# A change to a kernel

A Trainium2 kernel in raw Bass. Each change is traced through the code before it is run; then its result is given, and at the end why.

## The inputs

From the reference program:

~~~python
kernel_name = 'mk_adj_preln_d4_adj_256_8a90e8'
~~~

The reference program's inputs, by name, type and shape:

~~~text
x: float32 [2708, 256]
adj: float32 [2708, 2708]
L0_gnn_W: float32 [256, 256]
L0_gnn_a: float32 [512, 1]
L0_gnn_w_ih: float32 [768, 256]
L0_gnn_w_hh: float32 [768, 256]
L0_gnn_b_ih: float32 [768]
L0_gnn_b_hh: float32 [768]
L1_gnn_W: float32 [256, 256]
L2_gnn_W1: float32 [64, 256]
L2_gnn_W2: float32 [64, 64]
L2_gnn_W3: float32 [64, 256]
L2_gnn_U1: float32 [2, 256, 256]
L2_gnn_U2: float32 [2, 256, 256]
L2_gnn_ln_g: float32 [256]
L2_gnn_ln_b: float32 [256]
L3_gnn_W1: float32 [256, 32]
L3_gnn_W2: float32 [32, 256, 256]
L3_gnn_b: float32 [32, 256]
~~~

## The kernel

This version passes the check below. Parts that the changes do not touch are left out, as marked.

~~~python
import math
import concourse.bass as bass
from concourse import mybir
from contextlib import ExitStack
F32 = mybir.dt.float32
F16 = mybir.dt.float16
BF16 = mybir.dt.bfloat16
F8 = mybir.dt.float8e4
I32 = mybir.dt.int32
ALU = mybir.AluOpType
ACT = mybir.ActivationFunctionType
AX = mybir.AxisListType
N, D = 2708, 256
T = -(-N // 128)
NP = T * 128
DA = 64
K3 = 32
BANK = 512
CB = BANK // 128
CHUNKS = [(b, min(CB, T - b)) for b in range(0, T, CB)]
NCH = len(CHUNKS)
LCH = [(c, min(BANK, N - c)) for c in range(0, N, BANK)]
# ... lines 23 to 39 left out
W3C = K3 * D // BANK
# ... lines 41 to 67 left out
    def __init__(self, eng, sem, base=0):
        self.eng, self.sem, self.base, self.n = eng, sem, base, 0
# ... lines 70 to 75 left out
        self.eng, self.sem, self.n = eng, sem, 0
# ... lines 77 to 80 left out
    def after(self, k=None):
        self.eng.wait_ge(self.sem, k or self.n)
def reuse(eng, sem, t, per=1, buffers=2):
    if not (isinstance(t, int) and t < buffers):
        eng.wait_ge(sem, t * per + (1 - buffers) * per)
def moved(eng, sem, t, k):
    eng.wait_ge(sem[k], t * 8 + (16 - 8 * k))
def reuse_moved(eng, sem, t, k):
    if not (isinstance(t, int) and t < 2):
        eng.wait_ge(sem[k], t * 8 - 8 * k)
def cols(a, t, width=D, off=0, n=None):
    return a[:, bass.ds(t * width + off, n or width)]
# ... lines 93 to 96 left out
class Core:
    def __init__(self, nc, ctx):
# ... lines 99 to 106 left out
        self.onesh = sb("onesh", [128, 1], F16)
        self.deg = sb("deg", [128, T])
# ... lines 109 to 112 left out
        self.bank = [ctx.enter_context(nc.psum_tensor(f"bank{b}", [128, BANK], F32)) for b in range(8)]
# ... lines 114 to 116 left out
    def fence(self, eng):
        eng.sem_inc(self.fences[eng], 1)
def constants(core, x):
    nc = core.nc
    with nc.cleanup_on_exit(), ExitStack() as ctx:
# ... lines 122 to 130 left out
        def _(pool):
# ... lines 132 to 134 left out
            pool.memset(core.onesh[:], 1.0)
# ... lines 136 to 147 left out
def layernorm(core, name, src, relu=True, parts=False, scale_rows=None, affine=None, x_kept=None, weights=None,
              counted=0, loading=False):
    nc, X, H, HL = core.nc, core.X, core.H, core.HL
    with nc.cleanup_on_exit(), ExitStack() as ctx:
        sem = {k: nc.alloc_semaphore(f"{name}_{k}")
               for k in ("stats_done", "aggregated", "var_ready", "root_ready", "newton", "scales_ready",
                         "rows_done", "by_ready", "hi_done", "affine_loaded", "shifted", "affine_steps", "added",
                         "x_counted")}
# ... lines 156 to 176 left out
        def _(dve):
# ... lines 178 to 183 left out
            for n in range(LOADS):
                if loading:
                    dve.wait_ge(core.x_loaded[n], 16)
                for t in range(max(counted, T * n // LOADS), T * (n + 1) // LOADS):
                    dve.bn_stats(cols(stats, t, 6), cols(src, t)).then_inc(sem["stats_done"], 1)
            if counted < T:
                dve.wait_ge(sem["stats_done"], T - counted)
# ... lines 191 to 242 left out
def load_weight(sp, sem, dst, dram, rows=128):
    sp.dma_start(dst[:].rearrange("p (c n) -> p c n", n=dram.shape[1]),
                 dram.rearrange("(c p) n -> p c n", p=rows)).then_inc(sem, 16)
def transpose_parts(pe, ps, HL, t, idh):
    for c in range(2):
        pe.matmul(ps[:, c * 128:c * 128 + 128], hi(HL, t, c * 128, 128), idh[:], start=True, stop=False)
        last = pe.matmul(ps[:, c * 128:c * 128 + 128], lo(HL, t, c * 128, 128), idh[:],
                         start=False, stop=True)
    return last
def times_weight(pe, ps, xT, w, n=D, off=0, width=None, start=True, stop=True):
    width = width or n
    for c in range(2):
        last = pe.matmul(ps, xT[:, c * 128:c * 128 + 128], w[:, c * width + off:c * width + off + n],
                         start=start and c == 0, stop=stop and c == 1)
    return last
def attention_features(core, V, S, dB, dpB, dmin, W, a):
    nc, HL, idh = core.nc, core.HL, core.idh
    xt_bank, wh_bank = core.bank[0:2], core.bank[2:4]
    with nc.cleanup_on_exit(), ExitStack() as ctx:
        sem = lambda n: nc.alloc_semaphore(f"wh_{n}")
# ... lines 263 to 277 left out
        def _(pe):
            pe.wait_ge(loaded, 32)
            def transposes(t, k):
                reuse(pe, xT_ready, t)
                transpose_parts(pe, xt_bank[k], HL, t, idh).then_inc(xt_ready, 1)
# ... lines 283 to 288 left out
            for n, (b, m) in enumerate(CHUNKS):
                if n >= 2:
                    pe.wait_ge(dB_done, n - 1)
                for j in range(m):
                    last = pe.transpose(xt_bank[n % 2][:, j * 128:j * 128 + 128],
# ... lines 294 to 296 left out
        def _(act):
            def evacuate(t, k):
                reuse(act, wh_ready, t)
                act.wait_ge(xt_ready, t + 1)
                act.activation(xT[k][:], xt_bank[k][:, 0:D], ACT.Copy, scale=1 / SH).then_inc(xT_ready, 1)
            def rows(t, k):
                act.wait_ge(wh_ready, t + 1)
                act.activation(cols(V, t), wh_bank[k][:, 0:D], ACT.Copy).then_inc(rows_done, 1)
            pipelined(act, [(0, evacuate), (1, rows)])
            for n, (b, m) in enumerate(CHUNKS):
                act.wait_ge(stored, n + 1)
                act.activation(dB[:, b * 128:(b + m) * 128], xt_bank[n % 2][:, 0:m * 128],
                               ACT.Copy).then_inc(dB_done, 1)
        @block.vector
        def _(dve):
            dve.wait_ge(loaded, 32)
            def rest(t, k):
                ps = wh_bank[k][:, 0:D]
                reuse(dve, scored, t, 2)
                dve.wait_ge(rows_done, t + 1)
                for e in range(2):
                    dve.scalar_tensor_tensor(out=scr[:, e * D:e * D + D], in0=ps, scalar=1.0, in1=aB[:, e * D:e * D + D],
                                             op0=ALU.mult, op1=ALU.mult,
                                             accum_out=sd[:, 2 * k + e:2 * k + e + 1]).then_inc(scores, 1)
                dve.wait_ge(scores, t * 2 + 2)
                dve.tensor_copy(S[:, bass.ds(t, 1)], sd[:, 2 * k:2 * k + 1]).then_inc(scored, 1)
                dve.tensor_copy(dcol[:, bass.ds(t, 1)], sd[:, 2 * k + 1:2 * k + 2]).then_inc(scored, 1)
            pipelined(dve, [(0, rest)])
            dve.wait_ge(scored, 2 * T)
            dve.tensor_copy(rep[:].rearrange("p (t n) -> p t n", t=T),
                            dcol[:].unsqueeze(2).to_broadcast([128, T, 128])).then_inc(rep_ready, 1)
            dve.wait_ge(dB_done, NCH)
            c = Chain(dve, tail)
            c(dve.tensor_reduce(out=dmin[:], in_=dB[:, 0:N], op=ALU.min, axis=AX.X))
            c(dve.tensor_scalar(dmin[:], dmin[:], -1.0, None, ALU.add))
            dve.tensor_scalar(dpB[:], dB[:], dmin[:, 0:1], None, ALU.subtract)
def adjacency_times(pe, ps, a8, V, start=True):
    for j in range(T):
        for part in range(2):
            last = pe.matmul(ps, a8[:, j * 128:j * 128 + 128],
                             V[:, (2 * j + part) * D:(2 * j + part) * D + D],
                             start=start and j == 0 and part == 0, stop=j == T - 1 and part == 1)
    return last
def gat_gru(core, V, S, dpB, dmin, adj, adjT8, w_ih, w_hh, b_ih, b_hh):
    nc, X, H = core.nc, core.X, core.H
    p_bank, pv_bank, (a_bank, xt_bank, rz_bank, n_bank) = core.bank[0:2], core.bank[2:4], core.bank[4:8]
    PARTS = [T * n // NCH for n in range(NCH + 1)]
    with nc.cleanup_on_exit(), ExitStack() as ctx:
        sem = lambda n: nc.alloc_semaphore(f"gat_{n}")
        sb = lambda n, s, d=F32: core.sb(f"gat_{n}", s, d, ctx)
        loaded, bias_sum, padded = sem("loaded"), sem("bias_sum"), sem("padded")
        adj_loaded, a8_stored = ([sem(f"{n}{k}") for k in range(2)] for n in ("adj_loaded", "a8_stored"))
        masked, small, exp_done, merged, p_ready, rs_ready = (
            sem(n) for n in ("masked", "small", "exp_done", "merged", "p_ready", "rs_ready"))
        pT_ready, pT_done = sem("pT_ready"), sem("pT_done")
        aT_ready, a8_done, deg_ready, hc_ready = (sem(n) for n in ("aT_ready", "a8_done", "deg_ready", "hc_ready"))
        pv_ready, hp_ready, xt_ready, xT_ready, gates_ready, gates_read = (
            sem(n) for n in ("pv_ready", "hp_ready", "xt_ready", "xT_ready", "gates_ready", "gates_read"))
        w_high, w_low, xL_ready = (sem(n) for n in ("w_high", "w_low", "xL_ready"))
        counted = sem("counted")
        rz_done, reset_h, pre_n, n_done, gru_steps, updated = (
            sem(n) for n in ("rz_done", "reset_h", "pre_n", "n_done", "gru_steps", "updated"))
        weight_parts = [[sb(f"{n}{part}", [128, 6 * D], F16) for part in "HL"] for n in ("wih", "whh")]
        bi, bh = sb("bi", [128, 3 * D]), sb("bh", [128, 3 * D])
        A = [sb(f"A{k}", [128, NP]) for k in range(2)]
        P = [sb(f"P{k}", [128, NP]) for k in range(2)]
        E2 = sb("E2", [128, N])
        PT = [core.HL[:].bitcast(F32)[:, k * NP:(k + 1) * NP] for k in range(2)]
        a8 = [sb(f"a8{k}", [128, NP], F8) for k in range(2)]
        sm = sb("sm", [128, 16])
        rs = sb("rs", [128, 2])
        hp = [sb(f"hp{k}", [128, D]) for k in range(2)]
        hc = [sb(f"hc{k}", [128, D]) for k in range(2)]
        xH, xL = ([sb(f"x{part}{k}", [128, 2 * D], F16) for k in range(2)] for part in "HL")
        weights = [E2[:, 0:6 * D], P[1][:, 0:6 * D]]
        rz = [sb(f"rz{k}", [128, 2 * D]) for k in range(2)]
        hn = [sb(f"hn{k}", [128, D]) for k in range(2)]
        inn = [sb(f"in{k}", [128, D]) for k in range(2)]
        sk = lambda k, j: sm[:, 8 * k + j:8 * k + j + 1]
        block = ctx.enter_context(nc.Block())
        @block.sync
        def _(sp):
            load_weight(sp, loaded, weights[0], w_ih)
            load_weight(sp, loaded, weights[1], w_hh)
            sp.dma_start(bi[:], b_ih.partition_broadcast(128)).then_inc(loaded, 16)
            sp.dma_start(bh[:], b_hh.partition_broadcast(128)).then_inc(loaded, 16)
            def load(t, k):
                reuse(sp, p_ready, t)
                reuse(sp, aT_ready, t, NCH)
                sp.dma_start(A[k][:], adj[bass.ds(t * 128, 128), :]).then_inc(adj_loaded[k], 16)
            def store(t, k):
                sp.wait_ge(a8_done, t * NCH + NCH)
                sp.dma_start(adjT8[bass.ds(t * 128, 128), :], a8[k][:].bitcast(F16)).then_inc(a8_stored[k], 16)
            pipelined(sp, [(0, load), (1, store)])
# ... lines 391 to 401 left out
        def _(dve):
# ... lines 403 to 405 left out
            for i, (whole, (high, low)) in enumerate(zip(weights, weight_parts)):
                dve.wait_ge(w_high, i + 1)
                dve.scalar_tensor_tensor(out=low[:], in0=whole, scalar=SG, in1=high[:], op0=ALU.mult,
                                         op1=ALU.subtract).then_inc(w_low, 1)
            dve.wait_ge(w_low, 2)
            def mask(t, k):
                reuse(dve, pT_ready, t, NCH)
                moved(dve, adj_loaded, t, k)
                c = Chain(dve, small, t * 7)
                core.fence(dve)
                c(dve.tensor_copy(sk(k, 0), S[:, bass.ds(t, 1)]))
                core.fence(dve)
                c(dve.tensor_tensor_reduce(out=P[k][:, 0:N], in0=A[k][:, 0:N], in1=dpB[:, 0:N], scale=1.0,
                                           scalar=0.0, op0=ALU.mult, op1=ALU.max, accum_out=sk(k, 1)))
                c(dve.tensor_tensor(sk(k, 2), sk(k, 0), dmin[:, 0:1], ALU.add))
                c(dve.tensor_tensor(sk(k, 3), sk(k, 2), sk(k, 1), ALU.add))
                c(dve.scalar_tensor_tensor(out=sk(k, 4), in0=sk(k, 3), scalar=SLOPE, in1=sk(k, 3),
                                           op0=ALU.mult, op1=ALU.max))
                c(dve.tensor_tensor(sk(k, 5), sk(k, 2), sk(k, 4), ALU.subtract))
                c(dve.scalar_tensor_tensor(out=sk(k, 6), in0=sk(k, 2), scalar=SLOPE, in1=sk(k, 4),
                                           op0=ALU.mult, op1=ALU.subtract))
            def larger(t, k):
                dve.wait_ge(exp_done, t * 2 + 2)
                dve.tensor_tensor(P[k][:, 0:N], P[k][:, 0:N], E2[:], ALU.max).then_inc(merged, 1)
            def probabilities(t, k):
                dve.wait_ge(merged, t + 1)
                dve.scalar_tensor_tensor(out=P[k][:, 0:N], in0=P[k][:, 0:N], scalar=1.0, in1=A[k][:, 0:N],
                                         op0=ALU.mult, op1=ALU.mult, accum_out=sk(k, 7)).then_inc(p_ready, 1)
            def low_features(t, k):
                dve.wait_ge(xT_ready, t + 1)
                dve.tensor_tensor(xL[k][:], xt_bank[:], xH[k][:], ALU.subtract).then_inc(xL_ready, 1)
            def take_product(t, k):
                reuse(dve, xt_ready, t)
                dve.wait_ge(rs_ready, t + 1)
                dve.wait_ge(deg_ready, t + 1)
                dve.wait_ge(pv_ready, t + 1)
                dve.tensor_scalar(hp[k][:], pv_bank[k][:, 0:D], rs[:, k:k + 1], None,
                                  ALU.mult).then_inc(hp_ready, 1)
                dve.tensor_copy(core.deg[:, bass.ds(t, 1)], pv_bank[k][:, D:D + 1]).then_inc(hp_ready, 1)
            def row_scale(t, k):
                reuse(dve, hp_ready, t, 2)
                dve.wait_ge(p_ready, t + 1)
                dve.reciprocal(rs[:, k:k + 1], sk(k, 7)).then_inc(rs_ready, 1)
            def gates(t, k):
                reuse(dve, updated, t)
                dve.wait_ge(gates_ready, t + 1)
                dve.scalar_tensor_tensor(out=rz[k][:], in0=rz_bank[:], scalar=1 / SG, in1=bi[:, 0:2 * D], op0=ALU.mult,
                                         op1=ALU.add).then_inc(gates_read, 1)
                dve.scalar_tensor_tensor(out=inn[k][:], in0=n_bank[:, 0:D], scalar=1 / SG, in1=bi[:, 2 * D:], op0=ALU.mult,
                                         op1=ALU.add).then_inc(gates_read, 1)
                dve.scalar_tensor_tensor(out=hn[k][:], in0=n_bank[:, D:], scalar=1 / SG, in1=bh[:, 2 * D:], op0=ALU.mult,
                                         op1=ALU.add).then_inc(gates_read, 1)
            def candidate(t, k):
                dve.wait_ge(rz_done, t + 1)
                dve.scalar_tensor_tensor(out=hn[k][:], in0=rz[k][:, 0:D], scalar=1.0, in1=hn[k][:],
                                         op0=ALU.add, op1=ALU.mult).then_inc(reset_h, 1)
                dve.wait_ge(reset_h, t + 1)
                dve.scalar_tensor_tensor(out=inn[k][:], in0=hn[k][:], scalar=0.5, in1=inn[k][:],
                                         op0=ALU.mult, op1=ALU.add).then_inc(pre_n, 1)
            def update(t, k):
                dve.wait_ge(n_done, t + 1)
                c = Chain(dve, gru_steps, t * 3)
                c(dve.tensor_tensor(hn[k][:], cols(H, t), inn[k][:], ALU.subtract))
                c(dve.scalar_tensor_tensor(out=hn[k][:], in0=rz[k][:, D:], scalar=1.0, in1=hn[k][:],
                                           op0=ALU.add, op1=ALU.mult))
                c(dve.scalar_tensor_tensor(out=hn[k][:], in0=hn[k][:], scalar=0.5, in1=inn[k][:],
                                           op0=ALU.mult, op1=ALU.add))
                dve.tensor_tensor(cols(X, t), cols(X, t), hn[k][:], ALU.add).then_inc(updated, 1)
            def statistics(t, k):
                dve.wait_ge(updated, t + 1)
                dve.bn_stats(cols(core.stats, t, 6), cols(X, t)).then_inc(counted, 1)
            pipelined(dve, [(3, take_product), (0, mask), (1, row_scale), (7, statistics), (6, update), (4, gates),
                            (5, candidate), (0, larger), (3, low_features), (0, probabilities)])
        @block.scalar
        def _(act):
            act.wait_ge(loaded, 64)
            for whole, (high, _) in zip(weights, weight_parts):
                act.activation(high[:], whole, ACT.Copy, scale=SG).then_inc(w_high, 1)
            def gentle(t, k):
                reuse(act, merged, t, buffers=1)
                act.wait_ge(small, t * 7 + 7)
                act.activation(E2[:], P[k][:, 0:N], ACT.Exp, bias=sk(k, 6), scale=SLOPE).then_inc(exp_done, 1)
            def steep(t, k):
                act.wait_ge(exp_done, t * 2 + 1)
                act.activation(P[k][:, 0:N], P[k][:, 0:N], ACT.Exp, bias=sk(k, 5)).then_inc(exp_done, 1)
            def turned(t, k, n):
                b, m = CHUNKS[n]
                if n == 0:
                    reuse(act, pv_ready, t)
                act.wait_ge(pT_ready, t * NCH + n + 1)
                act.activation(PT[k][:, b * 128:(b + m) * 128], p_bank[n % 2][:, 0:m * 128],
                               ACT.Copy).then_inc(pT_done, 1)
            def adjacency(t, k, n):
                b, m = CHUNKS[n]
                if n == 0:
                    reuse(act, deg_ready, t)
                    reuse_moved(act, a8_stored, t, k)
                act.wait_ge(aT_ready, t * NCH + n + 1)
                core.fence(act)
                act.activation(a8[k][:, b * 128:(b + m) * 128], a_bank[:, 0:m * 128], ACT.Copy,
                               saturate=False).then_inc(a8_done, 1)
            def features(t, k):
                reuse(act, gates_ready, t)
                act.wait_ge(xt_ready, t + 1)
                act.activation(xH[k][:], xt_bank[:], ACT.Copy).then_inc(xT_ready, 1)
            def sigmoids(t, k):
                act.wait_ge(gates_read, t * 3 + 3)
                act.activation(rz[k][:], rz[k][:], ACT.Tanh, scale=0.5).then_inc(rz_done, 1)
            def tanh(t, k):
                act.wait_ge(pre_n, t + 1)
                act.activation(inn[k][:], inn[k][:], ACT.Tanh).then_inc(n_done, 1)
            copies = [[(1, lambda t, k, n=n: turned(t, k, n)), (0, lambda t, k, n=n: adjacency(t, k, n))]
                      for n in range(NCH)]
            pipelined(act, [*copies[0], *copies[1], (0, gentle), *copies[2], (0, steep), (3, features), *copies[3],
                            (4, sigmoids), *copies[4], (5, tanh), *copies[5]])
        @block.tensor
        def _(pe):
            pe.wait_ge(padded, 2)
            pe.wait_ge(loaded, 64)
            def transposes(t, k, n):
                b, m = CHUNKS[n]
                if n == 0:
                    pe.wait_ge(p_ready, t + 1)
                if not (isinstance(t, int) and t * NCH + n < 2):
                    pe.wait_ge(pT_done, t * NCH + n - 1)
                for j in range(m):
                    last = pe.transpose(p_bank[n % 2][:, j * 128:j * 128 + 128],
                                        P[k][:, (b + j) * 128:(b + j) * 128 + 128], core.idf[:])
                last.then_inc(pT_ready, 1)
            def adjacency(t, k, n):
                b, m = CHUNKS[n]
                upper = A[k][:].bitcast(BF16).rearrange("p (n h) -> p n h", h=2)[:, :, 1]
                if n == 0:
                    moved(pe, adj_loaded, t, k)
                    core.fence(pe)
                if not (isinstance(t, int) and t * NCH + n < 1):
                    pe.wait_ge(a8_done, t * NCH + n)
                for j in range(m):
                    last = pe.matmul(a_bank[:, j * 128:j * 128 + 128],
                                     upper[:, (b + j) * 128:(b + j) * 128 + 128], core.idb[:], start=True, stop=True)
                last.then_inc(aT_ready, 1)
            def degree(t, k):
                reuse(pe, hp_ready, t, 2)
                pe.wait_ge(a8_done, t * NCH + NCH)
                core.fence(pe)
                for j in range(T):
                    last = pe.matmul(pv_bank[k][:, D:D + 1], a8[k][:, j * 128:j * 128 + 128], core.onesh[:],
                                     start=j == 0, stop=j == T - 1)
                last.then_inc(deg_ready, 1)
            def product(t, k, n):
                if n == 0:
                    pe.wait_ge(pT_done, t * NCH + NCH)
                    pe.wait_ge(deg_ready, t + 1)
                    core.fence(pe)
                ps = pv_bank[k][:, 0:D]
                for j in range(PARTS[n], PARTS[n + 1]):
                    blk = slice(j * 128, j * 128 + 128)
                    last = pe.matmul(ps, PT[k][:, blk], V[:, j * D:j * D + D], start=j == 0, stop=j == T - 1)
                if n == NCH - 1:
                    last.then_inc(pv_ready, 1)
            def features(t, k):
                reuse(pe, xL_ready, t, buffers=1)
                pe.wait_ge(hp_ready, t * 2 + 2)
                pe.wait_ge(hc_ready, t + 1)
                for j, a in enumerate((hp[k], hp[k], hc[k], hc[k])):
                    last = pe.transpose(xt_bank[:, j * 128:j * 128 + 128],
                                        a[:, j % 2 * 128:j % 2 * 128 + 128], core.idf[:])
                last.then_inc(xt_ready, 1)
            def gates(t, k):
                reuse(pe, gates_read, t, 3, buffers=1)
                pe.wait_ge(xL_ready, t + 1)
                core.fence(pe)
                def times_parts(ps, sources, n, off):
                    pairs = [(x[k][:, i * D:i * D + D], weight_parts[i][part]) for i in sources
                             for x, part in ((xH, 0), (xL, 0), (xH, 1))]
                    for m, (x, w) in enumerate(pairs):
                        last = times_weight(pe, ps, x, w, n, off, 3 * D, start=m == 0, stop=m == len(pairs) - 1)
                    return last
                times_parts(rz_bank[:], (0, 1), 2 * D, 0)
                times_parts(n_bank[:, 0:D], (0,), D, 2 * D)
                times_parts(n_bank[:, D:], (1,), D, 2 * D).then_inc(gates_ready, 1)
            rounds = [[(2, lambda t, k, n=n: product(t, k, n)), (1, lambda t, k, n=n: transposes(t, k, n)),
                       (0, lambda t, k, n=n: adjacency(t, k, n))] for n in range(NCH)]
            pipelined(pe, [*rounds[0], *rounds[1], (3, features), *rounds[2], *rounds[3], *rounds[4], *rounds[5],
                           (1, degree), (3, gates)])
def degrees(core):
    nc, deg = core.nc, core.deg
    with nc.cleanup_on_exit(), ExitStack() as ctx:
        root_ready, newton, step = (nc.alloc_semaphore(f"deg_{n}") for n in ("root", "newton", "step"))
        root, a, b = (core.sb(f"deg_{n}_sb", [128, T], F32, ctx) for n in ("root", "a", "b"))
        block = ctx.enter_context(nc.Block())
        @block.scalar
        def _(act):
            act.activation(root[:], deg[:], ACT.Sqrt).then_inc(root_ready, 1)
        @block.vector
        def _(dve):
            c = Chain(dve, step)
            c(dve.tensor_scalar(a[:], deg[:], 1.0, None, ALU.add))
            c(dve.reciprocal(core.rdeg1[:], a[:]))
            rsqrt_vector(dve, root_ready, newton, deg, core.dinv, root, a, b)
def gcn(core, adjT8, W, W2, split):
    nc, X, HL = core.nc, core.X, core.HL
    y_bank, t_bank, o_bank = core.bank[0:2], core.bank[2:4], core.bank[4:6]
    with nc.cleanup_on_exit(), ExitStack() as ctx:
        sem = lambda n: nc.alloc_semaphore(f"gcn_{n}")
# ... lines 611 to 615 left out
        w_hi, w_lo, counted = sem("w_hi"), sem("w_lo"), sem("counted")
# ... lines 617 to 619 left out
        a8 = [sb(f"a8{k}", [128, NP], F8) for k in range(2)]
# ... lines 621 to 623 left out
        def _(sp):
            load_weight(sp, loaded, Wsb, W)
            def load(t, k):
                reuse(sp, y_ready, t)
                sp.dma_start(a8[k][:].bitcast(F16), adjT8[bass.ds(t * 128, 128), :]).then_inc(a8_loaded[k], 16)
# ... lines 629 to 644 left out
        def _(pe):
            pe.wait_ge(loaded, 16)
            def product(t, k):
                reuse(pe, y_done, t)
                moved(pe, a8_loaded, t, k)
                core.fence(pe)
                adjacency_times(pe, y_bank[k][:, 0:D], a8[k], HL).then_inc(y_ready, 1)
# ... lines 652 to 664 left out
        def _(act):
            def evacuate(t, k):
                reuse(act, o_ready, t)
                act.wait_ge(yt_ready, t + 1)
                act.activation(yT[k][:], t_bank[k][:, 0:D], ACT.Copy, scale=1 / SH).then_inc(yT_ready, 1)
            def high(n, _):
                if n < PIECES:
# ... lines 672 to 674 left out
                    act.activation(halves[n % RAWS][:, 0:PIECE], raw[n % RAWS][:], ACT.Copy, scale=SW).then_inc(w_hi, 1)
            unrolled(act, [(1, evacuate), (1, high)])
        @block.vector
        def _(dve):
# ... lines 679 to 692 left out
            def statistics(t, k):
                dve.wait_ge(added, t + 1)
                dve.bn_stats(cols(core.stats, t, 6), cols(X, t)).then_inc(counted, 1)
            unrolled(dve, [(0, scale), (2, add), (3, statistics), (2, low)])
def keys(core, name, src, kH, kL, qHL, shape, W1, W2, W3, x_kept=None, pending=None):
    nc = core.nc
    t_bank, k_bank, q1_bank, q_bank, m_bank, g_bank = core.bank[0:2], *core.bank[2:7]
    s_bank = core.bank[0:4]
# ... lines 701 to 704 left out
    BATCH = BANK // MOMENT
    BATCHES = [(b, min(BATCH, T - b)) for b in range(0, T, BATCH)]
    with nc.cleanup_on_exit(), ExitStack() as ctx:
        sem = lambda n: nc.alloc_semaphore(f"{name}_{n}")
# ... lines 709 to 718 left out
        xT = [sb(f"xT{k}", [128, 2 * BANK]) for k in range(2)]
        q1 = [sb(f"q1{k}", [DA, BANK]) for k in range(2)]
# ... lines 721 to 753 left out
        def _(pe):
            def transposes(n):
                b, m = CHUNKS[n]
                for c in range(2):
                    if n >= 1:
                        pe.wait_ge(xT_ready, n * 2 - 1 + c)
                    for i in range(m):
                        ps = t_bank[c][:, i * 128:i * 128 + 128]
                        if plain:
                            last = pe.transpose(ps, cols(src, b + i, D, c * 128, 128), core.idf[:])
                        else:
                            pe.matmul(ps, hi(src, b + i, c * 128, 128), core.idh[:], start=True, stop=False)
                            last = pe.matmul(ps, lo(src, b + i, c * 128, 128), core.idh[:], start=False, stop=True)
                    last.then_inc(xt_ready, 1)
            def product(n):
# ... lines 769 to 772 left out
                for c in range(2):
                    last = pe.matmul(q1_bank[0:DA, 0:w], w1[:, c * DA:c * DA + DA], xT[k][:, c * BANK:c * BANK + w],
# ... lines 775 to 777 left out
                for i in range(m):
                    for c in range(2):
                        last = pe.matmul(m_bank[:, i * DA:i * DA + DA], xT[k][:, c * BANK + i * 128:c * BANK + i * 128 + 128],
# ... lines 781 to 783 left out
                for c in range(2):
                    last = pe.matmul(k_bank[:, 0:w], wk[:, c * 128:c * 128 + 128], xT[k][:, c * BANK:c * BANK + w],
# ... lines 786 to 802 left out
            for n in range(NCH + 1):
                if n < NCH:
# ... lines 805 to 808 left out
                if n < NCH:
                    product(n)
            pe.wait_ge(gram_done, 2)
            pe.wait_ge(q_done, NCH)
            pe.wait_ge(k_lo, NCH)
# ... lines 814 to 821 left out
        def _(act):
            def evacuate(n):
                k, (b, m) = n % 2, CHUNKS[n]
                for c in range(2):
# ... lines 826 to 828 left out
                    act.activation(xT[k][:, c * BANK:c * BANK + m * 128], t_bank[c][:, 0:m * 128], ACT.Copy,
                                   scale=1.0 if plain else 1 / SH).then_inc(xT_ready, 1)
            def first_product(n):
# ... lines 832 to 835 left out
                act.activation(q1[k][:, 0:m * 128], q1_bank[0:DA, 0:m * 128], ACT.Copy).then_inc(q1_done, 1)
            def rows(n):
# ... lines 838 to 843 left out
                act.activation(row[k][:, 0:whole * ROW].rearrange("p (t n) -> p t n", n=ROW)[:, :, 0:DA],
                               m_bank[:, 0:whole * DA].rearrange("p (t n) -> p t n", n=DA),
                               ACT.Copy).then_inc(row_done, 1)
# ... lines 847 to 850 left out
            def high(n):
                b, m = CHUNKS[n]
                act.wait_ge(k_ready, n + 1)
                act.activation(span(kH, b, m), k_bank[:, 0:m * 128], ACT.Copy, scale=SQ).then_inc(k_hi, 1)
            def query_high(n):
                b, m = CHUNKS[n]
                act.wait_ge(q_ready, n + 1)
                act.activation(span(qHL, b, m), q_bank[:, 0:m * 128], ACT.Copy, scale=SQ).then_inc(q_hi, 1)
            for n in range(NCH + 1):
                if n < NCH:
# ... lines 861 to 863 left out
                if n < NCH:
# ... lines 865 to 867 left out
            act.wait_ge(gram_ready, NCH)
            act.activation(gram[:, DA:], g_bank[0:DA, 0:DA + 1], ACT.Copy, scale=1 / N).then_inc(gram_done, 1)
            for n, (b, m) in enumerate(BATCHES):
                act.wait_ge(second_ready, n + 1)
                act.activation(scr[:, b * DA:(b + m) * DA].rearrange("p (t n) -> p t n", n=DA),
                               s_bank[n % 4][:, 0:m * MOMENT].rearrange("p (t n) -> p t n", n=MOMENT)[:, :, 0:DA],
                               ACT.Copy).then_inc(rows_copied, 1)
# ... lines 875 to 877 left out
        def _(dve):
# ... lines 879 to 896 left out
            for n in range(NCH + 1):
                if n > 0:
                    keep_query(n - 1)
                if n < NCH:
                    keep(n)
                if plain:
                    for t in range(n * T // (NCH + 1), (n + 1) * T // (NCH + 1)):
# ... lines 904 to 924 left out
def diffusion_step(core, name, srcA, srcF, dstA, dstF, kH, kL, qHL, shape, adjT8, U1, U2, pending, evals, aim, bins,
                   depth, spare=None, counted=0):
    nc, H = core.nc, core.H
    l_bank, p_bank, pvf_bank, xt_bank = core.bank[0:2], core.bank[2:5], core.bank[5:7], core.bank[7]
    centre, spread, top, rise = shape
    with nc.cleanup_on_exit(), ExitStack() as ctx:
        sem = lambda n: nc.alloc_semaphore(f"{name}_{n}")
# ... lines 932 to 952 left out
        a8 = [sb(f"a8{k}", [128, NP], F8) for k in range(2)]
# ... lines 954 to 983 left out
        def _(sp):
            load_weight(sp, loaded, u1, U1)
            load_weight(sp, loaded, u2, U2)
            def load(p, q):
                for j in range(2):
                    t = p * 2 + j
                    reuse(sp, pv_ready, t)
                    sp.dma_start(a8[j][:].bitcast(F16),
                                 adjT8[bass.ds(t * 128, 128), :]).then_inc(a8_loaded[j], 16)
            def store(p, q, j):
                t = p * 2 + j
                sp.wait_ge(u_added, t + 1)
                sp.dma_start(pending[bass.ds(t * 128, 128), :], z[j][:]).then_inc(z_stored[j], 16)
# ... lines 997 to 1003 left out
        def _(pool):
# ... lines 1005 to 1014 left out
            def begin_steps():
                core.fence(pool)
# ... lines 1017 to 1046 left out
            def newton(p, q, j, dst, goal, done):
# ... lines 1048 to 1052 left out
                core.fence(pool)
# ... lines 1054 to 1088 left out
        def _(pe):
# ... lines 1090 to 1092 left out
            def transposes(p, j, n):
                t, nb = p * 2 + j, len(p_bank)
# ... lines 1095 to 1097 left out
                if not (isinstance(t, int) and t * NCH + n < nb):
                    pe.wait_ge(pT_done, t * NCH + n + 1 - nb)
                for i in range(m):
                    last = pe.transpose(p_bank[n % nb][:, i * 128:i * 128 + 128],
                                        M[j][:, (b + i) * 128:(b + i) * 128 + 128], core.idf[:])
                last.then_inc(pT_ready, 1)
            def logits(p, q, j, n):
                t = p * 2 + j
                c, m = LCH[n]
                if not (isinstance(t, int) and t * NL + n < 2):
# ... lines 1108 to 1112 left out
            def neighbours(p, j, n):
                t = p * 2 + j
                ps = pvf_bank[j][:, D:]
                if n == 0:
                    moved(pe, a8_loaded, t, j)
                    reuse(pe, u_added, t)
                    core.fence(pe)
                    for part, ap in enumerate((hi, lo)):
                        pe.matmul(ps, core.idh[:], ap(srcF, t), start=part == 0, stop=False)
                for i in range(T * n // 3, T * (n + 1) // 3):
                    for part, ap in enumerate((hi, lo)):
                        pe.matmul(ps, a8[j][:, i * 128:i * 128 + 128], ap(srcF, i), start=False,
                                  stop=i == T - 1 and part == 1)
            def attend(p, j, n):
                t = p * 2 + j
                pe.wait_ge(pT_done, t * NCH + (NCH // 2 if n == 0 else NCH))
# ... lines 1129 to 1133 left out
            def turn(p, j):
# ... lines 1135 to 1137 left out
                for i, a in enumerate((va, va, vf, vf)):
                    last = pe.transpose(xt_bank[:, i * 128:i * 128 + 128],
# ... lines 1140 to 1146 left out
            def all_transposes(p, j):
                for n in range(NCH):
# ... lines 1149 to 1168 left out
        def _(act):
            act.wait_ge(loaded, 32)
            act.activation(u1[:], u1[:], ACT.Copy, scale=1 / SH).then_inc(scaled, 1)
            def turned(p, j, n):
# ... lines 1173 to 1176 left out
                act.wait_ge(pT_ready, t * NCH + n + 1)
                act.activation(PT[:, b * 128:(b + m) * 128], p_bank[n % len(p_bank)][:, 0:m * 128],
                               ACT.Copy).then_inc(pT_done, 1)
            def evacuate(p, q, j, n):
# ... lines 1181 to 1185 left out
                act.activation(rows_of(p, q, j)[:, c:c + m], l_bank[n % 2][:, 0:m], ACT.Copy,
                               scale=1 / (SQ * SQ)).then_inc(l_done, 1)
            def exponentials(p, q, j):
# ... lines 1189 to 1191 left out
                act.activation(at(nm, q, j), e8[:, 0:1], ACT.Copy, scale=-1.0).then_inc(neg_max, 1)
# ... lines 1193 to 1198 left out
            def sums(p, q, j, r, S, which=(0, 1)):
                t = p * 2 + j
                for i in which:
                    func, a = ((ACT.Relu, under), (ACT.Sign, signs))[i]
                    n = 2 * r + i
                    if not (isinstance(t, int) and t == 0 and n == 0):
                        act.wait_ge(summed, t * 2 * evals + n)
                        core.fence(act)
                    act.activation(junk[:].bitcast(F8), rows_of(p, q, j)[:, 0:N], func, bias=S[q][:, j:j + 1], scale=-1.0,
                                   saturate=False, accum_out=at(a, q, j)).then_inc(summed, 1)
            def first_relu(p, q, j):
# ... lines 1210 to 1213 left out
                core.fence(act)
# ... lines 1215 to 1224 left out
            def second_sums(p, q, j):
                t = p * 2 + j
                act.wait_ge(aimed, t + 1)
                core.fence(act)
                sums(p, q, j, 1, second)
            def products(p, j):
                t = p * 2 + j
                act.wait_ge(taken, t * 2 + 2)
                if dstA is not None:
                    core.fence(act)
                    act.activation(cols(dstA, t), va[:], ACT.Copy).then_inc(v_hi, 1)
                    act.activation(hi(dstF, t), vf[:], ACT.Copy).then_inc(v_hi, 1)
                act.wait_ge(vt_ready, t + 1)
                act.activation(vT[:], xt_bank[:], ACT.Copy).then_inc(vT_ready, 1)
            def rows_turned(p, j):
                for n in range(NCH):
# ... lines 1241 to 1262 left out
        def _(dve):
            def steps(sem):
                core.fence(dve)
# ... lines 1266 to 1271 left out
            def take(p, q, j):
# ... lines 1273 to 1278 left out
                core.fence(dve)
# ... lines 1280 to 1283 left out
            def finish(p, j):
# ... lines 1285 to 1292 left out
                else:
                    if not (isinstance(p, int) and p == 0):
                        dve.wait_ge(z_stored[j], p * 16)
                    core.fence(dve)
                    dve.tensor_scalar(z[j][:], pvf_bank[j][:, 0:D], 1.0, None, ALU.mult).then_inc(u_added, 1)
            def largest(p, q, j):
                dve.wait_ge(l_done, (p * 2 + j) * NL + NL)
                core.fence(dve)
# ... lines 1301 to 1362 left out
            def keep(p, q, j):
                if not (isinstance(p, int) and p == 0):
                    dve.wait_ge(pT_ready, (p * 2 + j) * NCH - NCH)
# ... lines 1366 to 1504 left out
            def settle(p, q):
                valid = rows if isinstance(p, int) and p == T // 2 - 1 else None
                verify(q, valid)
                with dve.If(raised(1) > 0):
                    again(p, q, valid)
                    core.fence(dve)
                with dve.If(raised(0) > 0):
                    for j in range(2):
                        with dve.If(raised(2 + j) > 0):
                            first_ties(p, q, j)
                            with dve.If(raised(4 + j) > 0):
                                general(p, q, j)
                dve.sem_clear(search)
                c = Chain(dve, search)
                c(dve.scalar_tensor_tensor(out=need[:], in0=of(Z, q), scalar=1e-12, in1=kept[:],
                                           op0=ALU.mult, op1=ALU.max))
                dve.reciprocal(of(recips, q), need[:]).then_inc(p_ready, 1)
                dve.wait_ge(p_ready, p + 1)
            dve.wait_ge(padded, 22)
            dve.memset(flags[:], 0.0).then_inc(flag, 1)
            dve.wait_ge(flag, 1)
            take_1 = (3, lambda p, q: take(p, q, 1))
            finish_1 = (3, lambda p, q: finish(p, 1))
            take_0 = (2, lambda p, q: take(p, q, 0))
            finish_0 = (2, lambda p, q: finish(p, 0))
            largest_0, largest_1 = (0, lambda p, q: largest(p, q, 0)), (0, lambda p, q: largest(p, q, 1))
            below_0, below_1 = (1, lambda p, q: below(p, q, 0)), (1, lambda p, q: below(p, q, 1))
            sort = (1, lambda p, q: threshold(q, answer[q], (0, 1)))
            sort_0, sort_1 = ((1, lambda p, q, j=j: threshold(q, answer[q], (j,))) for j in range(2))
            keep_0, keep_1 = (1, lambda p, q: keep(p, q, 0)), (1, lambda p, q: keep(p, q, 1))
            check = (1, settle)
            def statistics(p, q):
                if p == T // 2 - 1:
                    for t in range(counted):
                        if t % 2 == 0:
                            dve.wait_ge(u_added, t + 1)
                        dve.bn_stats(cols(core.stats, t, 6), cols(H, t)).then_inc(h_counted, 1)
            if evals == 1:
                in_order(dve, [take_1, below_0, largest_0, below_1, finish_1,
                                take_0, sort, keep_0, largest_1, keep_1, finish_0, check], T // 2)
            else:
                in_order(dve, [take_1, largest_0, below_0, sort_0, finish_1, keep_0,
                                (2, statistics), take_0, largest_1, below_1, sort_1, finish_0, keep_1, check], T // 2)
def filters(core, X3, W1, parts_in, weights_loaded, b):
    nc, H, HL = core.nc, core.H, core.HL
    xt_bank, n_bank, w_bank = core.bank[0:2], core.bank[2:4], core.bank[4:8]
    wh, wl = parts_in[:, 0:2 * KF], parts_in[:, 2 * KF:4 * KF]
    with nc.cleanup_on_exit(), ExitStack() as ctx:
        sem = lambda n: nc.alloc_semaphore(f"fil_{n}")
        sb = lambda n, s, d=F32: core.sb(f"fil_{n}", s, d, ctx)
        loaded = sem("loaded")
        xt_ready, xT_ready, xT_lo, node_ready, node_done, nb_ready, nb_done = (
            sem(n) for n in ("xt_ready", "xT_ready", "xT_lo", "node_ready", "node_done", "nb_ready", "nb_done"))
        hw_ready, weighted, scaled, x_hi, x_lo = (
            sem(n) for n in ("hw_ready", "weighted", "scaled", "x_hi", "x_lo"))
        w1, bsb = sb("w1", [128, 2 * K3]), sb("b", [K3, D])
        xT = [sb(f"xT{k}", [128, D]) for k in range(2)]
        xTh = [sb(f"xTh{k}", [128, D], F16) for k in range(2)]
        xTl = [sb(f"xTl{k}", [128, D], F16) for k in range(2)]
        node = [sb(f"node{k}", [128, K3]) for k in range(2)]
        nodeT = [sb(f"nodeT{k}", [K3, 128]) for k in range(2)]
        acc = [sb(f"acc{k}", [128, D]) for k in range(2)]
        block = ctx.enter_context(nc.Block())
        @block.sync
        def _(sp):
            load_weight(sp, loaded, w1, W1)
            sp.dma_start(bsb[:], b).then_inc(loaded, 16)
            sp.wait_ge(loaded, 32)
        @block.vector
        def _(dve):
            def lows(t, k):
                reuse(dve, hw_ready, t, W3C)
                dve.wait_ge(xT_ready, t * 2 + 2)
                dve.tensor_tensor(xTl[k][:], xt_bank[k][:, 0:D], xTh[k][:], ALU.subtract).then_inc(xT_lo, 1)
            def weigh(t, k):
# ... lines 1580 to 1582 left out
                for n in range(K3):
                    ps = w_bank[n // 2 % 4][:, n % 2 * D:n % 2 * D + D]
                    if n % 2 == 0:
                        dve.wait_ge(hw_ready, t * W3C + n // 2 + 1)
                    if n == 0:
                        c(dve.tensor_scalar(acc[k][:], ps, node[k][:, 0:1], None, ALU.mult))
                    else:
                        c(dve.scalar_tensor_tensor(out=acc[k][:], in0=ps, scalar=node[k][:, n:n + 1],
# ... lines 1591 to 1595 left out
            def bias(t, k):
                dve.wait_ge(nb_ready, t + 1)
                dve.tensor_scalar(cols(H, t), n_bank[k][:, D:], 1.0, None, ALU.mult).then_inc(nb_done, 1)
            pipelined(dve, [(2, bias), (2, weigh), (3, low), (0, lows)])
        @block.scalar
        def _(act):
            def features(t, k):
                reuse(act, hw_ready, t, W3C)
                act.wait_ge(xt_ready, t + 1)
                act.activation(xT[k][:], xt_bank[k][:, 0:D], ACT.Copy, scale=1 / SH).then_inc(xT_ready, 1)
                act.activation(xTh[k][:], xt_bank[k][:, 0:D], ACT.Copy).then_inc(xT_ready, 1)
            def nodes(t, k):
                reuse(act, scaled, t)
                act.wait_ge(node_ready, t + 1)
                act.activation(node[k][:], n_bank[k][:, 0:K3], ACT.Copy).then_inc(node_done, 1)
                act.activation(nodeT[k][:], n_bank[k][0:K3, 128:256], ACT.Copy).then_inc(node_done, 1)
            def high(t, k):
                act.wait_ge(scaled, t + 1)
                core.fence(act)
                act.activation(hi(X3, t), acc[k][:], ACT.Copy).then_inc(x_hi, 1)
            pipelined(act, [(0, features), (1, nodes), (2, high)])
        @block.tensor
        def _(pe):
            pe.wait_ge(loaded, 32)
            def transposes(t, k):
                reuse(pe, xT_lo, t)
                transpose_parts(pe, xt_bank[k], HL, t, core.idh).then_inc(xt_ready, 1)
            def nodes(t, k):
                reuse(pe, nb_done, t)
                pe.wait_ge(xT_ready, t * 2 + 2)
                times_weight(pe, n_bank[k][:, 0:K3], xT[k], w1, K3)
                for c in range(2):
                    last = pe.matmul(n_bank[k][0:K3, 128:256], w1[:, c * K3:c * K3 + K3],
                                     xT[k][:, c * 128:c * 128 + 128], start=c == 0, stop=c == 1)
                last.then_inc(node_ready, 1)
            def bias(t, k):
                pe.wait_ge(node_done, t * 2 + 2)
                pe.matmul(n_bank[k][:, D:], nodeT[k][:], bsb[:], start=True, stop=True).then_inc(nb_ready, 1)
            def products(t, k):
                pe.wait_ge(xT_lo, t + 1)
                if isinstance(t, int) and t == 0:
                    pe.wait_ge(weights_loaded, 64)
                for n in range(W3C):
                    if not (isinstance(t, int) and t * W3C + n < 4):
                        pe.wait_ge(weighted, t * K3 + 2 * n - 6)
                    for c in range(2):
                        x, blk = slice(c * 128, c * 128 + 128), slice(c * KF + n * BANK, c * KF + (n + 1) * BANK)
# ... lines 1643 to 1647 left out
def gather(core, X3, adjT8, out):
    nc, X, H = core.nc, core.X, core.H
    with nc.cleanup_on_exit(), ExitStack() as ctx:
        sem = lambda n: nc.alloc_semaphore(f"out_{n}")
        a8_loaded, stored = ([sem(f"{n}{k}") for k in range(2)] for n in ("a8_loaded", "stored"))
        ready, summed, finished = sem("ready"), sem("summed"), sem("finished")
        a8 = [core.sb(f"out_a8{k}", [128, NP], F8, ctx) for k in range(2)]
# ... lines 1655 to 1657 left out
        def _(sp):
            def load(t, k):
                reuse(sp, ready, t)
                sp.dma_start(a8[k][:].bitcast(F16), adjT8[bass.ds(t * 128, 128), :]).then_inc(a8_loaded[k], 16)
            def store(t, k):
                sp.wait_ge(finished, t + 1)
                sp.dma_start(out[bass.ds(t * 128, 128), :], y[k][:]).then_inc(stored[k], 16)
# ... lines 1665 to 1668 left out
        def _(pe):
            def product(t, k):
                reuse(pe, summed, t)
                moved(pe, a8_loaded, t, k)
                core.fence(pe)
                adjacency_times(pe, core.bank[k][:, 0:D], a8[k], X3).then_inc(ready, 1)
            pipelined(pe, [(0, product)])
        @block.vector
        def _(dve):
            def add(t, k):
                reuse_moved(dve, stored, t, k)
                dve.wait_ge(ready, t + 1)
                dve.scalar_tensor_tensor(out=y[k][:], in0=core.bank[k][:, 0:D], scalar=1 / SX,
# ... lines 1682 to 1686 left out
def build(nc, x, adj, L0_W, L0_a, L0_w_ih, L0_w_hh, L0_b_ih, L0_b_hh, L1_W, L2_W1, L2_W2, L2_W3, L2_U1, L2_U2,
          L2_g, L2_b, L3_W1, L3_W2, L3_b, out):
    with ExitStack() as whole:
        core = Core(nc, whole)
# ... lines 1691 to 1696 left out
            S, dmin, dpB = (core.sb(n, [128, m], F32, ctx) for n, m in (("S", T), ("dmin", 1), ("dpB", NP)))
# ... lines 1698 to 1702 left out
        layernorm(core, "ln1", core.X, parts=True, scale_rows=core.dinv, counted=T)
        split = nc.dram_tensor("split", [128, 4 * KF], F16, kind="Internal").ap()
        gcn(core, adjT8, L1_W, L3_W2, split)
        layernorm(core, "ln2", core.X, parts=True, counted=T)
# ... lines 1707 to 1716 left out
        with ExitStack() as ctx:
            parts_in = core.sb("parts_in", [128, 4 * KF], F16, ctx)
            weights_loaded = ctx.enter_context(nc.semaphore("weights_loaded"))
            layernorm(core, "ln2b", core.H, relu=False, affine=(L2_g, L2_b), x_kept=x_kept,
                      weights=(parts_in, split, weights_loaded), counted=T - 3)
            layernorm(core, "ln3", core.X, parts=True, counted=T)
# ... lines 1723 to 1761 left out
~~~

## The check

Each version is built for the chip and then run in the instruction-level simulator with its race detector on. The run must end, and the outputs must be finite and agree with the reference within bounds. A version can fail by a data race, a semaphore race, a deadlock, NaN or inf, wrong values, a read of memory that it has not written, or a refusal by the build. The simulator fills memory that was never written with NaN and refuses most reads of bytes that still belong to an earlier tile. The race detector takes semaphore waits and drains, with what follows from them, as order. Queue order serves between TensorE's matmuls and transposes, except in the row-tile case below; on another engine it does not order a compute instruction's write after an earlier compute instruction's read, whatever the distance. It also counts as data races, when nothing orders them, two engines on one PSUM bank and 32-partition quadrant, reads included; two matmuls from different row tiles of one tiling mode into one bank and quadrant; and two Pool instructions in which different Q7 cores both read or both write the same 16 partitions, the cores being counted from each operand's start partition. A wait on an engine's compute instruction covers its earlier compute instructions. Most reads of SBUF or PSUM bytes last written under another tensor's name are refused, padding included.

## Change 1, to the kernel above

~~~diff
--- before.py
+++ after.py
@@ -339,7 +339,8 @@
     return last
 def gat_gru(core, V, S, dpB, dmin, adj, adjT8, w_ih, w_hh, b_ih, b_hh):
     nc, X, H = core.nc, core.X, core.H
-    p_bank, pv_bank, (a_bank, xt_bank, rz_bank, n_bank) = core.bank[0:2], core.bank[2:4], core.bank[4:8]
+    p_bank, a_bank, (sums_bank, xt_bank, rz_bank, n_bank) = core.bank[0:2], core.bank[2:4], core.bank[4:8]
+    pv_bank, deg_sum = [sums_bank[:, k * D:(k + 1) * D] for k in range(2)], a_bank[1][:, BANK - 1:BANK]
     PARTS = [T * n // NCH for n in range(NCH + 1)]
     with nc.cleanup_on_exit(), ExitStack() as ctx:
         sem = lambda n: nc.alloc_semaphore(f"gat_{n}")
@@ -353,7 +354,7 @@
         pv_ready, hp_ready, xt_ready, xT_ready, gates_ready, gates_read = (
             sem(n) for n in ("pv_ready", "hp_ready", "xt_ready", "xT_ready", "gates_ready", "gates_read"))
         w_high, w_low, xL_ready = (sem(n) for n in ("w_high", "w_low", "xL_ready"))
-        counted = sem("counted")
+        counted, deg_done = sem("counted"), sem("deg_done")
         rz_done, reset_h, pre_n, n_done, gru_steps, updated = (
             sem(n) for n in ("rz_done", "reset_h", "pre_n", "n_done", "gru_steps", "updated"))
         weight_parts = [[sb(f"{n}{part}", [128, 6 * D], F16) for part in "HL"] for n in ("wih", "whh")]
@@ -437,13 +438,12 @@
             def take_product(t, k):
                 reuse(dve, xt_ready, t)
                 dve.wait_ge(rs_ready, t + 1)
-                dve.wait_ge(deg_ready, t + 1)
                 dve.wait_ge(pv_ready, t + 1)
-                dve.tensor_scalar(hp[k][:], pv_bank[k][:, 0:D], rs[:, k:k + 1], None,
+                core.fence(dve)
+                dve.tensor_scalar(hp[k][:], pv_bank[k], rs[:, k:k + 1], None,
                                   ALU.mult).then_inc(hp_ready, 1)
-                dve.tensor_copy(core.deg[:, bass.ds(t, 1)], pv_bank[k][:, D:D + 1]).then_inc(hp_ready, 1)
             def row_scale(t, k):
-                reuse(dve, hp_ready, t, 2)
+                reuse(dve, hp_ready, t)
                 dve.wait_ge(p_ready, t + 1)
                 dve.reciprocal(rs[:, k:k + 1], sk(k, 7)).then_inc(rs_ready, 1)
             def gates(t, k):
@@ -502,8 +502,11 @@
                     reuse_moved(act, a8_stored, t, k)
                 act.wait_ge(aT_ready, t * NCH + n + 1)
                 core.fence(act)
-                act.activation(a8[k][:, b * 128:(b + m) * 128], a_bank[:, 0:m * 128], ACT.Copy,
+                act.activation(a8[k][:, b * 128:(b + m) * 128], a_bank[n % 2][:, 0:m * 128], ACT.Copy,
                                saturate=False).then_inc(a8_done, 1)
+            def degree(t, k):
+                act.wait_ge(deg_ready, t + 1)
+                act.activation(core.deg[:, bass.ds(t, 1)], deg_sum, ACT.Copy).then_inc(deg_done, 1)
             def features(t, k):
                 reuse(act, gates_ready, t)
                 act.wait_ge(xt_ready, t + 1)
@@ -517,7 +520,7 @@
             copies = [[(1, lambda t, k, n=n: turned(t, k, n)), (0, lambda t, k, n=n: adjacency(t, k, n))]
                       for n in range(NCH)]
             pipelined(act, [*copies[0], *copies[1], (0, gentle), *copies[2], (0, steep), (3, features), *copies[3],
-                            (4, sigmoids), *copies[4], (5, tanh), *copies[5]])
+                            (4, sigmoids), *copies[4], (5, tanh), *copies[5], (1, degree)])
         @block.tensor
         def _(pe):
             pe.wait_ge(padded, 2)
@@ -538,26 +541,27 @@
                 if n == 0:
                     moved(pe, adj_loaded, t, k)
                     core.fence(pe)
-                if not (isinstance(t, int) and t * NCH + n < 1):
-                    pe.wait_ge(a8_done, t * NCH + n)
+                if not (isinstance(t, int) and t * NCH + n < 2):
+                    pe.wait_ge(a8_done, t * NCH + n - 1)
+                if n == 1:
+                    reuse(pe, deg_done, t)
                 for j in range(m):
-                    last = pe.matmul(a_bank[:, j * 128:j * 128 + 128],
+                    last = pe.matmul(a_bank[n % 2][:, j * 128:j * 128 + 128],
                                      upper[:, (b + j) * 128:(b + j) * 128 + 128], core.idb[:], start=True, stop=True)
                 last.then_inc(aT_ready, 1)
             def degree(t, k):
-                reuse(pe, hp_ready, t, 2)
                 pe.wait_ge(a8_done, t * NCH + NCH)
                 core.fence(pe)
                 for j in range(T):
-                    last = pe.matmul(pv_bank[k][:, D:D + 1], a8[k][:, j * 128:j * 128 + 128], core.onesh[:],
+                    last = pe.matmul(deg_sum, a8[k][:, j * 128:j * 128 + 128], core.onesh[:],
                                      start=j == 0, stop=j == T - 1)
                 last.then_inc(deg_ready, 1)
             def product(t, k, n):
                 if n == 0:
                     pe.wait_ge(pT_done, t * NCH + NCH)
-                    pe.wait_ge(deg_ready, t + 1)
+                    reuse(pe, hp_ready, t)
                     core.fence(pe)
-                ps = pv_bank[k][:, 0:D]
+                ps = pv_bank[k]
                 for j in range(PARTS[n], PARTS[n + 1]):
                     blk = slice(j * 128, j * 128 + 128)
                     last = pe.matmul(ps, PT[k][:, blk], V[:, j * D:j * D + D], start=j == 0, stop=j == T - 1)
@@ -565,7 +569,7 @@
                     last.then_inc(pv_ready, 1)
             def features(t, k):
                 reuse(pe, xL_ready, t, buffers=1)
-                pe.wait_ge(hp_ready, t * 2 + 2)
+                pe.wait_ge(hp_ready, t + 1)
                 pe.wait_ge(hc_ready, t + 1)
                 for j, a in enumerate((hp[k], hp[k], hc[k], hc[k])):
                     last = pe.transpose(xt_bank[:, j * 128:j * 128 + 128],
~~~

### Trace

1. The hunks in order:
- Bank map: `p_bank` keeps banks 0-1. `a_bank` becomes the pair 2-3, `sums_bank` is bank 4, and 5-7 are unchanged. `pv_bank[k]` becomes columns 0-255 or 256-511 of bank 4; `deg_sum` is column 511 of bank 3.
- New semaphore `deg_done`.
- `take_product` drops its `deg_ready` wait and the `core.deg` copy, and gains a fence; `hp_ready` now counts 1 per tile, also in `row_scale`.
- ACT `adjacency` reads `a_bank[n % 2]`. A new ACT `degree` copies `deg_sum` to `core.deg` and raises `deg_done`.
- ACT's pipeline list gains `(1, degree)` at its end.
- PE `adjacency` alternates banks, with a wait one chunk looser plus a `deg_done` wait at n = 1. PE `degree` targets `deg_sum` without its `hp_ready` wait. `product` trades `deg_ready` for `reuse(pe, hp_ready, t)`.
- PE `features` waits for `hp_ready >= t + 1`.

2. Constants: N = 2708 gives T = 22, so `CHUNKS` is five chunks of 4 blocks and one of 2, and NCH = 6. Chunks n = 1, 3, 5 use bank 3. Chunks 1 and 3 fill columns 0-511; chunk 5 fills columns 0-255. The body of `pipelined` is left out, but each pair holds a stage lag and a function. The printed waits agree: lag 0 loads, lag 1 transposes, lag 2 multiplies, all in list order within a round.

3. Legality and counts. `deg_sum` is an fp32 PSUM column, written by PE and read by ACT; both are legal. `pv_bank[k]` is already an access pattern, so using it without `[:]` is consistent, and each half is 256 fp32 columns inside one bank. `hp_ready` gets one increment per tile: `row_scale` and `product` use per = 1, and `features` waits t + 1. No old factor of 2 remains in the printed consumers. The counts close.

4. Does the alternating `a_bank` keep chunks apart? For t = 0, n = 2, PE waits `a8_done >= 1`, which is chunk 0's evacuation from bank 2. For n = 3 it waits `>= 2`, chunk 1 out of bank 3. For t = 1, n = 0 it waits `>= 5`, so chunk 4 of tile 0 has left bank 2. For t = 1, n = 1 it waits `>= 6`, so tile 0's chunk 5 has left bank 3. Adjacency against its own evacuation closes on `pe.wait_ge(a8_done, t * NCH + n - 1)`.

5. Does the next adjacency overwrite a degree sum before ACT takes it? `if n == 1: reuse(pe, deg_done, t)` for t = 2 waits `deg_done >= 1`, so degree 0 has been copied. For t = 21 it waits `>= 20`, degree 19. Degree(t-2) ran in round t-1, before chunk 1 of round t. This direction closes.

6. Can degree(t) write bank 3 while that bank is still being read? The PE list is rounds[0] to rounds[5], then `(1, degree)`. In round 1 PE issues adjacency(1, 5) into bank 3 columns 0-255, raising `aT_ready` to 12, transposes and products of that round aside. It then reaches `gates` only after degree(0), whose wait is `pe.wait_ge(a8_done, t * NCH + NCH)` with t = 0, which is `a8_done >= 6`. That covers tile 0 only.

7. Continuing round 1: adjacency(1, 5) itself waited for `a8_done >= 1*6 + 5 - 1 = 10`, so four chunks of tile 1 are out, including chunk 3. Column 511 therefore holds no unread data, and the old bits are cleared by `start=j == 0`. Values are safe on that side.
The evacuation of chunk 5 is different. ACT waits `aT_ready >= 12`, then reads `a_bank[1][:, 0:256]` and raises `a8_done` to 12. PE's degree(0) never waits for 12, and `core.fence(pe)` only does a `sem_inc`; it waits for nothing. So ACT's read of bank 3 and PE's 22 matmuls into column 511 of bank 3, on all four quadrants, have no order between them.

8. Could another wait supply the order? ACT's read would need to come after degree(0), but ACT's `degree` sits after `*copies[5]` and so after that read. PE would need `a8_done >= 12` before degree(0); in round 1 nothing between adjacency(1, 5) and degree(0) waits for it. The waits of transposes(0, 5) are on `p_ready` and `pT_done`. `pT_done` at most reaches chunk 3 of tile 0 (value 4), and those ACT copies precede the chunk 5 adjacency copy in ACT's list. The question stays open as an unordered pair. The Trainium skill's PSUM page says that a TensorE write and a ScalarE read of one bank and quadrant collide even at disjoint columns.

9. A middle trip, round 10: degree(9) waits `a8_done >= 60`; adjacency(10, 5) has waited for 64; ACT's chunk 5 copy raises 66. The same pair recurs every round until the last adjacency tile. The old code put the degree in `pv_bank[k]`, away from `a_bank`, so the same weak wait harmed nothing there.

10. The other merged bank: does product(t) meet `take_product(t-1)` in bank 4? In round i, PE begins with product(i-2, 0), whose guards are `pT_done` for its own tile and `reuse(pe, hp_ready, t)`, meaning `hp_ready >= t - 1`. With t = 1 the reuse passes without a wait. DVE's `take_product(0)` runs in round 3 after `pv_ready >= 1`, raised by product(0, 5) in round 2, and reads columns 0-255 of bank 4. Product(1, 0) starts round 3 and writes columns 256-511.

11. What orders those two? The first PE wait naming take 0 is in `features`, `hp_ready >= 1`, which follows rounds[1]; product(1, 0) and product(1, 1) come earlier. `pT_done >= 12` comes from ACT's turned(1) copies, which need `p_ready` for tile 1 and never `hp_ready`. DVE raised that `p_ready` in its round 1. DVE's read and PE's writes of bank 4 are therefore unordered too. The data itself would survive, as the finished half only loses its written-bits.

12. Remaining places: `core.deg` is now written by ACT. Its later readers open a new block, and whether block ends order them is not printed in this function, so nothing rests on that. `rs` reuse by `row_scale` follows `hp_ready`, which closes.

13. Two unordered bank pairs follow from printed waits: degree(t) against the chunk 5 evacuation of tile t+1 in bank 3, and product(t+1) against `take_product(t)` in bank 4. The first is met in round 1 and does not depend on timing for lack of order. No cycle of waits or illegal operand was found ahead of it. The forecast is a data race, in the form of a PSUM bank conflict.

Verdict before the run: it fails with a data race (chance of passing: 4 in 100).

### Result

The version failed with a data race.

~~~text
PsumBankConflict: PSUM bank conflict (core 0): Activation READ(bank3) and the earlier PE WRITE(bank3) both use PSUM bank 3, partitions 0-31, and nothing orders them: the earlier instruction is PE instruction #242 and engine Activation is only synchronized with PE instructions through #220.
Prior Instruction I-2248 :  PE Matmult out=[dt.float32@bank3_set+511:[[512, 128], [1, 1]]] in=[dt.float16@onesh_set:[[1, 128], [1, 1]], dt.float8e4@gat_a80_set+2688:[[2816, 128], [1, 128]]] start_tensor_calc=False stop_tensor_calc=True tile_size=(128, 128) tile_position=(0, 0)  update:S[gat_deg_ready]++1
Current Instruction I-1630 : ACT Activation out=[dt.float8e4@gat_a81_set+2560:[[2816, 128], [1, 256]]] in=[dt.float32@bank3_set:[[512, 128], [1, 256]], 0, 1, 0] func=ActivationFunctionType.Copy  update:S[gat_a8_done]++1
~~~

## Trying a fix

Step 7 found it: PE #242 (I-2248) ends degree(0), 22 matmuls past #220; ACT's I-1630 evacuates tile 1's chunk 5 from bank 3. Degree must fit between chunk 5 and the next chunk 1, copy included. Step 11's bank 4 pair needs `hp_ready >= t`.

~~~diff
--- before.py
+++ after.py
@@ -520,6 +520,6 @@
             copies = [[(1, lambda t, k, n=n: turned(t, k, n)), (0, lambda t, k, n=n: adjacency(t, k, n))]
                       for n in range(NCH)]
-            pipelined(act, [*copies[0], *copies[1], (0, gentle), *copies[2], (0, steep), (3, features), *copies[3],
-                            (4, sigmoids), *copies[4], (5, tanh), *copies[5], (1, degree)])
+            pipelined(act, [*copies[0], (1, degree), *copies[1], (0, gentle), *copies[2], (0, steep), (3, features),
+                            *copies[3], (4, sigmoids), *copies[4], (5, tanh), *copies[5]])
         @block.tensor
         def _(pe):
@@ -545,5 +545,5 @@
                     pe.wait_ge(a8_done, t * NCH + n - 1)
                 if n == 1:
-                    reuse(pe, deg_done, t)
+                    reuse(pe, deg_done, t, buffers=1)
                 for j in range(m):
                     last = pe.matmul(a_bank[n % 2][:, j * 128:j * 128 + 128],
@@ -560,5 +560,5 @@
                 if n == 0:
                     pe.wait_ge(pT_done, t * NCH + NCH)
-                    reuse(pe, hp_ready, t)
+                    reuse(pe, hp_ready, t, buffers=1)
                     core.fence(pe)
                 ps = pv_bank[k]
@@ -591,6 +591,6 @@
             rounds = [[(2, lambda t, k, n=n: product(t, k, n)), (1, lambda t, k, n=n: transposes(t, k, n)),
                        (0, lambda t, k, n=n: adjacency(t, k, n))] for n in range(NCH)]
-            pipelined(pe, [*rounds[0], *rounds[1], (3, features), *rounds[2], *rounds[3], *rounds[4], *rounds[5],
-                           (1, degree), (3, gates)])
+            pipelined(pe, [*rounds[0], (1, degree), *rounds[1], (3, features), *rounds[2], *rounds[3], *rounds[4],
+                           *rounds[5], (3, gates)])
 def degrees(core):
     nc, deg = core.nc, core.deg
~~~

In round i, degree(i-1) waits for `a8_done >= 6 * i`, so bank 3 is drained; adjacency(i, 1) then waits for `deg_done >= i`. Product(t) waits for `hp_ready >= t`, so take_product(t-1) has left bank 4. The new risk is a cycle, but ACT's degree needs only PE work before adjacency(i, 1), and take_product only products of the round before. Left-out code of `pipelined` is a smaller doubt. Chance of passing: 86 in 100.

The patched version passed the check.

The run confirms the patched order in the simulator; it was not run on a chip. It cures both pairs and keeps the `a_bank` pair. "Degree must fit" is too strong: the gap from chunk 1's copy to chunk 3 could also hold degree and its copy, and at its old place degree could wait for the next tile's chunk 5 copy, given a last-tile case. "Take_product only products" omits `rs_ready` and `xt_ready`. The product overlap with the previous `take_product` is given up. The bank 4 hunk was not tested alone; round order rests on left-out `pipelined`.

## Why change 1 failed

The deciding rule is the check's: two engines on one bank and quadrant must be ordered, reads included, and disjoint columns do not help. Before the change `degree` wrote `pv_bank[k]`, and adjacency had its own bank, so the weak `a8_done` wait was harmless.

A chip is exposed to harm: the Trainium skill's PSUM page measures such a pair as `PSUM_COLLISION` and says colliding reads mostly get wrong data. Not run on a chip.

The trace in hindsight. The forecast was right. Steps 6 to 8 decided it. The recounted 6, 10 and 12, and step 9's 60, 64 and 66, hold.

Step 11 is false in "The data itself would survive": the stored half does, but colliding reads mostly return wrong data, so DVE's read could be corrupted.

Its bank 4 pair, product(1, 0) against `take_product(0)`, follows from the printed waits, but the failing run stopped before it. In the kernel before the change, `pv_bank[k]` used separate banks, and degree's `reuse(pe, hp_ready, t, 2)` guarded their reuse. The patched version orders the pair with `buffers=1`.

Step 2's round order was inferred from the left-out `pipelined`; #220 and #242 support it. Step 12 left block ends open. Step 8 is false in one detail: transposes(0, 5) waits only on `pT_done`, since the `p_ready` wait stands under `if n == 0`; its conclusion does not rest on that.

To carry over. When a change lets two uses share a PSUM bank, as a small accumulator in spare columns does, check that waits, direct or through other engines, order every access by one engine to a bank and quadrant against every access by another engine, reads and the next tile's pipelined evacuation included; disjoint columns do not help.
